# A change to a kernel

A Trainium2 kernel in Tile for eight cores. Each change is traced through the code before it is run; then its result is given, and at the end why.

## The reference

~~~python
import numpy as np
import jax
import jax.numpy as jnp
def _softmax(x, axis=-1):
    return jax.nn.softmax(x, axis=axis)
def _gelu(x):
    return jax.nn.gelu(x, approximate=True)
def _silu(x):
    return jax.nn.silu(x)
def _sigmoid(x):
    return jax.nn.sigmoid(x)
def _layernorm(x, axis=-1, eps=1e-05):
    m = jnp.mean(x, axis=axis, keepdims=True)
    v = jnp.var(x, axis=axis, keepdims=True)
    return (x - m) / jnp.sqrt(v + eps)
def _scatter_add(tgt, idx, src, axis=0):
    return tgt.at[idx].add(src)
def _segment_sum(src, seg, n):
    return jax.ops.segment_sum(src, seg, n)
kernel_name = 'mk_macaron_d1_jaxref_r8_4dd77e'
def setup_float32(seed: int=0):
    np.random.seed(seed)
    _w = jnp.asarray
    def _L0_attn_setup():
        import jax, jax.numpy as jnp
        import numpy as np
        from math import sqrt
        HEADS = 16
        MODEL_DIM = 128
        DIM_PER_HEAD = MODEL_DIM // HEADS
        MAX_REL_POS = 32
        ROPE_BASE = 10000.0
        NEG_INF = -1e+18
        def _rope_cos_sin(seq_len, dim):
            inv_freq = 1.0 / ROPE_BASE ** (jnp.arange(0, dim, 2, dtype=jnp.float32) / dim)
            t = jnp.arange(seq_len, dtype=jnp.float32)
            ang = jnp.outer(t, inv_freq)
            return (jnp.cos(ang), jnp.sin(ang))
        def _apply_rotary_interleave(x, cos, sin):
            B, H, L, D = x.shape
            x_ = x.reshape(B, H, L, D // 2, 2)
            xe, xo = (x_[..., 0], x_[..., 1])
            c = cos[None, None, :, :]
            s = sin[None, None, :, :]
            oe = xe * c - xo * s
            oo = xe * s + xo * c
            return jnp.stack([oe, oo], axis=-1).reshape(B, H, L, D)
        key = jax.random.key(0)
        ks = jax.random.split(key, 6)
        B, L = (2, 128)
        scale = 0.02
        x = jax.random.normal(ks[0], (B, L, MODEL_DIM), dtype=jnp.float32)
        w_q = jax.random.normal(ks[1], (MODEL_DIM, MODEL_DIM), dtype=jnp.float32) * scale
        w_k = jax.random.normal(ks[2], (MODEL_DIM, MODEL_DIM), dtype=jnp.float32) * scale
        w_v = jax.random.normal(ks[3], (MODEL_DIM, MODEL_DIM), dtype=jnp.float32) * scale
        w_o = jax.random.normal(ks[4], (MODEL_DIM, MODEL_DIM), dtype=jnp.float32) * scale
        rel_emb = jax.random.normal(ks[5], (2 * MAX_REL_POS + 1, DIM_PER_HEAD), dtype=jnp.float32) * scale
        return {'x': x, 'w_q': w_q, 'w_k': w_k, 'w_v': w_v, 'w_o': w_o, 'rel_emb': rel_emb}
    _L0_attn_in = _L0_attn_setup()
    def _L0_ffn_setup():
        import jax, jax.numpy as jnp
        import numpy as np
        NUM_EXPERTS = 8
        HIDDEN = 128
        FFN = 512
        BATCH = 2
        SEQ = 256
        key = jax.random.key(0)
        k_x, k_g, k_u, k_d = jax.random.split(key, 4)
        scale_in = 1.0 / np.sqrt(HIDDEN)
        scale_mid = 1.0 / np.sqrt(FFN)
        return {'hidden_states': jax.random.normal(k_x, (BATCH, SEQ, HIDDEN), dtype=jnp.float32), 'Wg': jax.random.normal(k_g, (NUM_EXPERTS, HIDDEN, FFN), dtype=jnp.float32) * scale_in, 'Wu': jax.random.normal(k_u, (NUM_EXPERTS, HIDDEN, FFN), dtype=jnp.float32) * scale_in, 'Wd': jax.random.normal(k_d, (NUM_EXPERTS, FFN, HIDDEN), dtype=jnp.float32) * scale_mid}
    _L0_ffn_in = _L0_ffn_setup()
    _d = {'L0_attn_x': _L0_attn_in['x'], 'L0_attn_w_q': _L0_attn_in['w_q'], 'L0_attn_w_k': _L0_attn_in['w_k'], 'L0_attn_w_v': _L0_attn_in['w_v'], 'L0_attn_w_o': _L0_attn_in['w_o'], 'L0_attn_rel_emb': _L0_attn_in['rel_emb'], 'L0_ffn_Wg': _L0_ffn_in['Wg'], 'L0_ffn_Wu': _L0_ffn_in['Wu'], 'L0_ffn_Wd': _L0_ffn_in['Wd']}
    _x0 = _d['L0_attn_x']
    _d['L0_attn_x'] = jax.random.normal(jax.random.fold_in(jax.random.key(0), 1), (8, 512, 128), dtype=_x0.dtype)
    del _x0
    return _d
def reference_float32(L0_attn_x, L0_attn_w_q, L0_attn_w_k, L0_attn_w_v, L0_attn_w_o, L0_attn_rel_emb, L0_ffn_Wg, L0_ffn_Wu, L0_ffn_Wd):
    def _L0_attn_ref(x, w_q, w_k, w_v, w_o, rel_emb):
        import jax, jax.numpy as jnp
        import numpy as np
        from math import sqrt
        HEADS = 16
        MODEL_DIM = 128
        DIM_PER_HEAD = MODEL_DIM // HEADS
        MAX_REL_POS = 32
        ROPE_BASE = 10000.0
        NEG_INF = -1e+18
        def _rope_cos_sin(seq_len, dim):
            inv_freq = 1.0 / ROPE_BASE ** (jnp.arange(0, dim, 2, dtype=jnp.float32) / dim)
            t = jnp.arange(seq_len, dtype=jnp.float32)
            ang = jnp.outer(t, inv_freq)
            return (jnp.cos(ang), jnp.sin(ang))
        def _apply_rotary_interleave(x, cos, sin):
            B, H, L, D = x.shape
            x_ = x.reshape(B, H, L, D // 2, 2)
            xe, xo = (x_[..., 0], x_[..., 1])
            c = cos[None, None, :, :]
            s = sin[None, None, :, :]
            oe = xe * c - xo * s
            oo = xe * s + xo * c
            return jnp.stack([oe, oo], axis=-1).reshape(B, H, L, D)
        B, L, _ = x.shape
        def shape(t):
            return t.reshape(B, L, HEADS, DIM_PER_HEAD).transpose(0, 2, 1, 3)
        q = shape(x @ w_q.T)
        k = shape(x @ w_k.T)
        v = shape(x @ w_v.T)
        cos, sin = _rope_cos_sin(L, DIM_PER_HEAD)
        q = _apply_rotary_interleave(q, cos, sin)
        k = _apply_rotary_interleave(k, cos, sin)
        q = q / sqrt(DIM_PER_HEAD)
        scores = jnp.einsum('bhqd,bhkd->bhqk', q, k)
        pos = jnp.arange(L)
        rel_idx = jnp.clip(pos[None, :] - pos[:, None], -MAX_REL_POS, MAX_REL_POS) + MAX_REL_POS
        rel = rel_emb[rel_idx]
        scores = scores + jnp.einsum('bhqd,qkd->bhqk', q, rel)
        causal = jnp.tril(jnp.ones((L, L), dtype=bool))
        scores = jnp.where(causal[None, None], scores, NEG_INF)
        attn = jax.nn.softmax(scores, axis=-1)
        ctx = jnp.einsum('bhqk,bhkd->bhqd', attn, v)
        ctx = ctx + jnp.einsum('bhqk,qkd->bhqd', attn, rel)
        out = ctx.transpose(0, 2, 1, 3).reshape(B, L, MODEL_DIM) @ w_o.T
        return out
    def _L0_ffn_ref(hidden_states, Wg, Wu, Wd):
        import jax, jax.numpy as jnp
        import numpy as np
        NUM_EXPERTS = 8
        HIDDEN = 128
        FFN = 512
        BATCH = 2
        SEQ = 256
        B, S, H = hidden_states.shape
        x = hidden_states.reshape(-1, H)
        def expert_step(acc, w):
            wg, wu, wd = w
            h = jax.nn.silu(x @ wg) * (x @ wu)
            return (acc + h @ wd, None)
        acc, _ = jax.lax.scan(expert_step, jnp.zeros_like(x), (Wg, Wu, Wd))
        return acc.reshape(B, S, H)
    x = L0_attn_x
    x = x + 0.5 * _L0_ffn_ref(_layernorm(x, axis=-1), L0_ffn_Wg, L0_ffn_Wu, L0_ffn_Wd)
    x = x + _L0_attn_ref(_layernorm(x, axis=-1), L0_attn_w_q, L0_attn_w_k, L0_attn_w_v, L0_attn_w_o, L0_attn_rel_emb)
    x = x + 0.5 * _L0_ffn_ref(_layernorm(x, axis=-1), L0_ffn_Wg, L0_ffn_Wu, L0_ffn_Wd)
    return x
_drawn_inputs = setup_float32
def setup_float32(seed=0):
    import zlib
    import numpy as np
    out = dict(_drawn_inputs(seed))
    spreads = {}
    factors = {'L0_attn_w_q': 8.0,
     'L0_attn_w_k': 8.0,
     'L0_attn_w_v': 8.0,
     'L0_attn_w_o': 8.0,
     'L0_attn_rel_emb': 8.0}
    for name, (base, spread) in spreads.items():
        noise = np.random.default_rng([zlib.crc32(name.encode()), seed]).standard_normal(out[name].shape)
        drawn = base * np.exp(spread * noise) if base else spread * noise
        out[name] = jnp.asarray(drawn.astype(out[name].dtype))
    for name, factor in factors.items():
        out[name] = (out[name] * factor).astype(out[name].dtype)
    return out
def setup_inputs():
    return {k: jnp.asarray(v).astype(jnp.bfloat16) for k, v in setup_float32(0).items()}
def reference(**inputs):
    out = reference_float32(**{k: v.astype(jnp.float32) for k, v in inputs.items()})
    return jax.tree.map(lambda v: v.astype(jnp.bfloat16), out)
~~~

## The kernel

This version passes the check below.

~~~python
import numpy as np
import ml_dtypes
import concourse.bass as bass
from concourse import mybir
ACT = mybir.ActivationFunctionType
ALU = mybir.AluOpType
BF = mybir.dt.bfloat16
F32 = mybir.dt.float32
I32 = mybir.dt.int32
L, C, H, D, E, F = 512, 128, 16, 8, 8, 512
NB = L // 128
HL = L // 2
def input_shard_spec():
    return {"L0_attn_x": (("core_a", "core_b", "hbm"), None, None)}
def _bf(a):
    return np.ascontiguousarray(a).astype(ml_dtypes.bfloat16)
def _consts():
    p = np.arange(128)
    d, j4, c4, h16 = p % 8, (p // 8) % 4, p // 32, p // 8
    inv = 1.0 / 10000.0 ** (np.arange(0, D, 2) / D)
    iv = inv[d // 2]
    angk = np.arange(L)[None, :] * iv[:, None]
    trigk = np.stack([np.cos(angk), np.sin(angk)], 1)
    qc = np.arange(128)
    pos = 16 * (qc // 4)[None, :] + 4 * c4[:, None] + (qc % 4)[None, :]
    angq = pos * iv[:, None]
    trigq = np.stack([np.cos(angq), np.sin(angq)], 1)
    trig = np.concatenate([trigq.reshape(128, 256), trigk.reshape(128, 1024)], 1)
    m4 = (j4[:, None] == np.arange(4)[None, :]) * 1.0
    sel = np.zeros((128, 4, 32))
    for c in range(4):
        for q in range(4):
            for dd in range(8):
                sel[32 * c + 8 * q + dd, c, dd] = 1.0
    bsel = np.zeros((128, 128))
    for i in range(4):
        bsel[32 * i + 8, 32 * i:32 * i + 32] = 1.0
    a1 = np.zeros((128, 64))
    for j in range(32):
        a1[32 - j, j] += 1.0
        a1[0, j] -= 1.0
        a1[j + 1, 32 + j] += 1.0
        a1[0, 32 + j] -= 1.0
    same_d = d[:, None] == d[None, :]
    repk = np.stack([same_d & (h16[:, None] == (4 * g + j4)[None, :]) for g in range(4)], 1) * 1.0
    repq = np.stack([same_d & (c4[:, None] == c4[None, :]) & (j4[:, None] == j) for j in range(4)], 1) * 1.0
    cb = np.concatenate([sel.reshape(128, 128), bsel, a1, repk.reshape(128, 512), repq.reshape(128, 512)], 1)
    return _bf(np.eye(128)), _bf(cb), m4.astype(np.float32), trig.astype(np.float32)
def kernel(tc, ins, outs):
    nc = tc.nc
    PE, DVE, SC, GP, SP = nc.tensor, nc.vector, nc.scalar, nc.gpsimd, nc.sync
    id_np, cb_np, cf_np, trig_np = _consts()
    id_d = nc.inline_tensor(id_np, name="cst_id")
    cb_d = nc.inline_tensor(cb_np, name="cst_bf")
    cf_d = nc.inline_tensor(cf_np, name="cst_f32")
    trig_d = nc.inline_tensor(trig_np, name="cst_trig")
    x_d = ins["L0_attn_x"]
    out_d = outs[0]
    WR = 272
    d_r = nc.dram_tensor("scr_r", [128 * WR], BF)
    d_t = nc.dram_tensor("scr_t", [128 * 1280], BF)
    d_j = nc.dram_tensor("scr_j", [256], BF)
    with tc.sbuf_pool(name="cst", bufs=1) as cst, tc.sbuf_pool(name="wrk", bufs=1) as wrk, tc.sbuf_pool(name="rot", bufs=3) as rot, tc.psum_pool(name="ps", bufs=1) as ps:
        x0 = cst.tile([128, NB, C], BF, name="x0")
        ident = cst.tile([128, 128], BF, name="ident")
        wg = cst.tile([128, E, F], BF, name="wg")
        wu = cst.tile([128, E, F], BF, name="wu")
        wd = cst.tile([128, E, 4, C], BF, name="wd")
        cb = cst.tile([128, cb_np.shape[1]], BF, name="cb")
        m4 = cst.tile([128, 4], F32, name="m4")
        trig = cst.tile([128, 1280], F32, name="trig")
        wqkvo = cst.tile([128, 4, C], BF, name="wqkvo")
        rel = cst.tile([33, D], BF, name="rel")
        rel0 = cst.tile([128, D], BF, name="rel0")
        zero = cst.tile([128, 1280], BF, name="zero")
        GP.memset(zero[:], 0.0)
        SP.dma_start(out=x0[:], in_=x_d[0].rearrange("(b p) c -> p b c", p=128))
        SC.dma_start(out=ident[:], in_=id_d[:, :])
        def ld(eng, t, nm, e0, e1):
            if nm == "Wd":
                eng.dma_start(out=t[:, e0:e1], in_=ins["L0_ffn_Wd"][e0:e1].rearrange("e (j p) c -> p e j c", p=128))
            else:
                eng.dma_start(out=t[:, e0:e1], in_=ins["L0_ffn_" + nm][e0:e1].rearrange("e p f -> p e f"))
        ld(SP, wg, "Wg", 0, 1)
        ld(SC, wu, "Wu", 0, 1)
        ld(SP, wd, "Wd", 0, 1)
        ld(SC, wu, "Wu", 1, 2)
        for e0, e1 in ((1, 2), (2, 4), (4, 6), (6, 8)):
            ld(SP, wg, "Wg", e0, e1)
            if e0 > 1:
                ld(SP, wu, "Wu", e0, e1)
            ld(SP, wd, "Wd", e0, e1)
            if e0 == 2:
                SP.dma_start(out=rel[:], in_=ins["L0_attn_rel_emb"][0:33, :])
                SP.dma_start(out=cb[:], in_=cb_d[:, :])
                for i, n in enumerate("qkvo"):
                    SP.dma_start(out=wqkvo[:, i, :], in_=ins[f"L0_attn_w_{n}"][:, :])
        SP.dma_start(out=m4[:], in_=cf_d[:, :])
        SP.dma_start(out=rel0[:], in_=ins["L0_attn_rel_emb"][0:1, :].to_broadcast([128, D]))
        SP.dma_start(out=trig[:], in_=trig_d[:, :])
        SP.dma_start(out=d_r[:].rearrange("(p f) -> p f", p=128), in_=zero[:, 0:WR])
        SP.dma_start(out=d_t[:].rearrange("(p f) -> p f", p=128), in_=zero[:])
        sel = cb[:, 0:128].rearrange("p (c r) -> p c r", c=4)
        bsel, a1 = cb[:, 128:256], cb[:, 256:320]
        repk = cb[:, 320:832].rearrange("p (g m) -> p g m", g=4)
        repq = cb[:, 832:1344].rearrange("p (g m) -> p g m", g=4)
        trigq = trig[:, 0:256].rearrange("p (t q) -> p t q", t=2)
        trigk = trig[:, 256:1280].rearrange("p (t l) -> p t l", t=2)
        wT = cst.tile([128, 5, C], BF, name="wT")
        wop = cst.tile([128, 4, C], BF, name="wop")
        rw = cst.tile([128, WR], BF, name="rw")
        tw = cst.tile([128, 1280], BF, name="tw")
        vs = cst.tile([128, NB, H, 32], BF, name="vs")
        warm = cst.tile([128, 8], F32, name="warm")
        GP.memset(warm[:], 0.0)
        mhalf = cst.tile([128, 2], F32, name='mhalf')
        GP.memset(mhalf[:], -0.5)
        SC.activation(warm[:], warm[:], ACT.Silu)
        def s_tile(nm):
            return ps.tile([128, 2, 512], F32, name=nm, tag="s", bufs=3)
        def y_tile(nm, shape=(128, 512), dt=F32):
            return ps.tile(list(shape), dt, name=nm, tag="y", bufs=2)
        def layernorm(xs, b0, nm, xT, tp):
            st = wrk.tile([128, 2, 6], F32, name=f"st{nm}")
            mv = wrk.tile([128, 2, 2], F32, name=f"mv{nm}")
            hv = wrk.tile([128, 2], F32, name=f"hv{nm}")
            tt = wrk.tile([128, 2], F32, name=f"nt{nm}")
            ri = wrk.tile([128, 2], I32, name=f"ri{nm}")
            rs = ri[:].bitcast(F32)
            xh = wrk.tile([128, 2, C], BF, name=f"xh{nm}")
            for b in range(2):
                DVE.bn_stats(out=st[:, b], in_=xs[:, b0 + b])
                DVE.bn_aggr(out=mv[:, b], in_=st[:, b])
            GP.tensor_scalar(hv[:], mv[:, :, 1], 1e-5, None, ALU.add)
            GP.tensor_tensor(rs, hv[:], mhalf[:], ALU.pow)
            for b in range(2):
                DVE.tensor_scalar(xh[:, b], xs[:, b0 + b], mv[:, b, 0:1], rs[:, b:b + 1], ALU.subtract, ALU.mult)
                PE.transpose(tp[:, b * 128:(b + 1) * 128], xh[:, b], ident[:])
            SC.copy(out=xT, in_=tp[:, 0:HL])
        def ffn_stream(xT, y, nm):
            pend = []
            started = [False, False]
            left = [E * 4 * 2] * 2
            def down():
                if not pend:
                    return
                h, e, js, hs = pend.pop()
                for jj, j in enumerate(js):
                    for hi, hf in enumerate(hs):
                        for b in range(2):
                            left[hf] -= 1
                            col = (jj * len(hs) + hi) * HL + b * 128
                            PE.matmul(y[hf][:, b * 128:(b + 1) * 128], lhsT=h[:, col:col + 128], rhs=wd[:, e, j], start=not started[hf], stop=left[hf] < 2, skip_group_check=True)
                            started[hf] = True
            def step(e, js, hs):
                p = s_tile("p" + nm)
                for w, t in ((wg, 0), (wu, 1)):
                    for jj, j in enumerate(js):
                        n = len(hs) * HL
                        PE.matmul(p[:, t, jj * n:(jj + 1) * n], lhsT=w[:, e, j * 128:(j + 1) * 128], rhs=xT[:, hs[0] * HL:hs[0] * HL + n], start=jj == 0, stop=True, skip_group_check=True)
                s = rot.tile([128, 512], BF, name="s" + nm, tag="fs")
                h = rot.tile([128, 512], BF, name="h" + nm, tag="fh")
                SC.activation(s[:], p[:, 0], ACT.Silu)
                DVE.tensor_tensor(h[:], p[:, 1], s[:], ALU.mult)
                down()
                pend.append((h, e, js, hs))
            return step, down
        def prep_weights():
            wps = ps.tile([128, 4, C], BF, name="wps", tag="s", bufs=3)
            for i in range(3):
                PE.transpose(wps[:, i], wqkvo[:, i], ident[:])
            DVE.tensor_scalar(wT[:, 0], wps[:, 0], float(D) ** -0.5, None, ALU.mult)
            DVE.tensor_copy(wT[:, 2], wps[:, 1])
            DVE.tensor_copy(wT[:, 4], wps[:, 2])
            yield
            for k in (0, 2):
                src = wT[:, k].rearrange("p (a t) -> p a t", t=2)
                dst = wT[:, k + 1].rearrange("p (a t) -> p a t", t=2)
                GP.tensor_scalar(dst[:, :, 0], src[:, :, 1], -1.0, None, ALU.mult)
                GP.tensor_copy(dst[:, :, 1], src[:, :, 0])
            wopad = wrk.tile([128, H, 32], BF, name="wopad")
            GP.memset(wopad[:], 0.0)
            GP.tensor_copy(wopad[:, :, 0:D], wqkvo[:, 3].rearrange("p (h d) -> p h d", h=H))
            GP.memset(vs[:], 0.0)
            GP.memset(vs[:, :, :, D:D + 1], 1.0)
            yield
            wps = ps.tile([128, 4, C], BF, name="wps2", tag="s", bufs=3)
            for g in range(4):
                PE.transpose(wps[:, g], wopad[:, 4 * g:4 * g + 4].rearrange("p a b -> p (a b)"), ident[:])
            SC.copy(out=wop[:], in_=wps[:])
            yield
            relrep = wrk.tile([33, 16, D], BF, name="relrep")
            GP.tensor_copy(relrep[:], rel[:].unsqueeze(1).to_broadcast([33, 16, D]))
            pr = s_tile("pr")
            PE.matmul(pr[:, 0, 0:32], lhsT=relrep[:].rearrange("p a b -> p (a b)"), rhs=a1[0:33, 32:64], start=True, stop=True)
            PE.matmul(pr[0:32, 1, 0:D], lhsT=a1[0:33, 0:32], rhs=rel[:], start=True, stop=True)
            xr = wrk.tile([128, 32], BF, name="xr")
            DVE.tensor_copy(xr[:], pr[:, 0, 0:32])
            xj = wrk.tile([32, D], BF, name="xj")
            DVE.tensor_copy(xj[:], pr[0:32, 1, 0:D])
            SP.dma_start(out=d_j[:].rearrange("(j d) -> j d", d=D), in_=xj[:])
            SP.dma_start(out=bass.AP(d_r, 113, [[8 * WR + 1, 16], [WR, 8], [1, 32]]), in_=xr[:])
            SP.dma_start(out=bass.AP(d_t, 0, [[1288, 128], [1, 256]]), in_=bass.AP(d_j, 0, [[0, 128], [1, 256]]))
            SP.dma_start(out=rw[:], in_=d_r[:].rearrange("(p f) -> p f", p=128))
            SP.dma_start(out=tw[:], in_=d_t[:].rearrange("(p f) -> p f", p=128))
            yield
        qbd = [cst.tile([128, 4, 4, 64], BF, name=f"qbd{i}") for i in range(2)]
        qb4 = [cst.tile([128, 4, 4, 64], BF, name=f"qb4{i}") for i in range(2)]
        ktr = cst.tile([128, 4, L], BF, name="ktr")
        x1 = cst.tile([128, NB, C], F32, name="x1")
        x2 = cst.tile([128, NB, C], F32, name="x2")
        xTa = [cst.tile([128, HL], BF, name=f"xTa{i}") for i in range(2)]
        xTc = cst.tile([128, L], BF, name="xTc")
        def prep_attn(hf):
            t0 = hf * HL
            tp = ps.tile([128, 512], BF, name="tpa", tag="s", bufs=3)
            layernorm(x1, 2 * hf, f"n{hf}", xTa[hf][:], tp)
            yield
            xT = xTa[hf]
            xc = xT[:].rearrange("p (n c q) -> p c n q", c=4, q=4)
            pq = s_tile("pq")
            for t in range(2):
                PE.matmul(pq[:, 1, t * HL:(t + 1) * HL], lhsT=wT[:, 2 + t], rhs=xT[:], start=t == 0, stop=True, skip_group_check=True)
            for t in range(2):
                for g in range(4):
                    for c in range(4):
                        PE.matmul(pq[32 * c:32 * c + 32, 0, (t * 4 + g) * 64:(t * 4 + g + 1) * 64], lhsT=wT[:, t, 32 * g:32 * g + 32], rhs=xc[:, c], start=t == 0 and g == 0, stop=True, skip_group_check=True)
            tk = rot.tile([128, 2, HL], F32, name="tk", tag="tk", bufs=2)
            DVE.tensor_tensor(tk[:], pq[:, 1].rearrange("p (t l) -> p t l", t=2), trigk[:, :, t0:t0 + HL], ALU.mult)
            kT = rot.tile([128, HL], BF, name="kT", tag="kT", bufs=2)
            DVE.tensor_tensor(kT[:], tk[:, 0], tk[:, 1], ALU.add)
            tq = rot.tile([128, 2, 4, 64], F32, name="tq", tag="tk", bufs=2)
            for t in range(2):
                DVE.tensor_tensor(tq[:, t], pq[:, 0, t * 256:(t + 1) * 256].rearrange("p (g q) -> p g q", g=4), trigq[:, t, hf * 64:hf * 64 + 64].unsqueeze(1).to_broadcast([128, 4, 64]), ALU.mult)
            qc = rot.tile([128, 4, 64], BF, name="qc", tag="qc", bufs=2)
            DVE.tensor_tensor(qc[:], tq[:, 0], tq[:, 1], ALU.add)
            yield
            for j in range(4):
                DVE.tensor_scalar(qbd[hf][:, j], qc[:], m4[:, j:j + 1], None, ALU.mult)
            pk = s_tile("pk")
            for g in range(4):
                PE.matmul(pk[:, g // 2, (g % 2) * HL:(g % 2 + 1) * HL], lhsT=repk[:, g], rhs=kT[:], start=g % 2 == 0, stop=True, skip_group_check=True)
            SC.copy(out=ktr[:, :, t0:t0 + HL], in_=pk[:].rearrange("p a (g l) -> p (a g) l", g=2))
            yield
            pb = s_tile("pb")
            for j in range(4):
                PE.matmul(pb[:, j // 2, (j % 2) * 256:(j % 2 + 1) * 256], lhsT=repq[:, j], rhs=qc[:].rearrange("p g q -> p (g q)"), start=j % 2 == 0, stop=True, skip_group_check=True)
            DVE.tensor_tensor(
                qb4[hf][:].rearrange("p j g (n q) -> p (j g n) q", q=4),
                pb[:].rearrange("p a (m q) -> p (a m) q", q=4),
                m4[:].unsqueeze(1).to_broadcast([128, 256, 4]),
                ALU.mult,
            )
            yield
            pv = s_tile("pv")
            for b in range(2):
                PE.matmul(pv[:, 0, b * 128:(b + 1) * 128], lhsT=xT[:, b * 128:(b + 1) * 128], rhs=wT[:, 4], start=b == 0, stop=True, skip_group_check=True)
            for b in range(2):
                DVE.tensor_tensor(vs[:, 2 * hf + b, :, 0:D], pv[:, 0, b * 128:(b + 1) * 128].rearrange("p (h d) -> p h d", d=D), rel0[:].unsqueeze(1).to_broadcast([128, H, D]), ALU.add)
            yield
        def scores(qb, kb):
            hf, w = qb // 2, (qb % 2) * 32
            pt = rot.tile([128, 4, H, 32], BF, name="pt", tag="pt", bufs=4)
            bs = range(8) if kb == qb else (range(2) if kb == qb - 1 else ())
            for pr in range(2):
                S = s_tile("S")
                Sv = S[:].rearrange("p c (g j q) -> p c g j q", g=4, j=4)
                for g in range(4):
                    for ci in range(2):
                        c = 2 * pr + ci
                        r = slice(32 * c, 32 * c + 32)
                        PE.matmul(Sv[:, ci, g], lhsT=ktr[r, g, kb * 128:kb * 128 + 128], rhs=qbd[hf][r, :, g, w:w + 32], start=g == 0, stop=g == 3 and not bs, skip_group_check=True)
                for b in bs:
                    c0 = (144 if kb == qb else 16) - 16 * b
                    for ci in range(2):
                        c = 2 * pr + ci
                        r = slice(32 * c, 32 * c + 32)
                        PE.matmul(Sv[:, ci, :, :, 4 * b:4 * b + 4], lhsT=rw[r, c0:c0 + 128], rhs=qb4[hf][r, :, :, w + 4 * b:w + 4 * b + 4].rearrange("p j g q -> p g j q"), start=False, stop=b == bs[-1], skip_group_check=True)
                ph = pt[:, 2 * pr:2 * pr + 2].rearrange("p c h q -> p c (h q)")
                SC.activation(ph, S[:], ACT.Exp)
                if kb == qb:
                    for ci in range(2):
                        c = 2 * pr + ci
                        GP.affine_select(pt[:, c].rearrange("p h (b q) -> p h b q", q=4), pt[:, c].rearrange("p h (b q) -> p h b q", q=4), [[0, 16], [16, 8], [1, 4]], ALU.is_ge, 0.0, base=4 * c, channel_multiplier=-1)
            return pt, bs
        class Query:
            def __init__(self, qb):
                self.qb = qb
                self.ctx = y_tile("ctx", (128, 4, 128))
                self.rb = y_tile("rb", (128, 8, H, 4))
                self.rstart = [True] * 4
            def accumulate(self, kb, pt, bs):
                qb, ctx, rb = self.qb, self.ctx, self.rb
                for g in range(4):
                    for i in range(4):
                        h = 4 * g + i
                        PE.matmul(ctx[32 * i:32 * i + 32, g].rearrange("p (b c q) -> p c b q", c=4, q=4), lhsT=vs[:, kb, h], rhs=pt[:, :, h].rearrange("p c (b q) -> p c b q", q=4), start=kb == 0 and g == 0, stop=False, skip_group_check=True)
                for m in range(len(bs) * 4):
                    b, c = m // 4, m % 4
                    t0 = (4 * m + (0 if kb == qb else 128)) * D
                    PE.matmul(rb[32 * c:32 * c + 32, b], lhsT=tw[:, t0:t0 + 32], rhs=pt[:, c, :, 4 * b:4 * b + 4], start=self.rstart[c], stop=kb == qb, skip_group_check=True)
                    self.rstart[c] = False
            def finish(self):
                qb, ctx, rb = self.qb, self.ctx, self.rb
                mm = rot.tile([128, 8, H, 4], BF, name="mm", tag="mm", bufs=2)
                DVE.tensor_tensor(mm[:].rearrange("p b h q -> p (b h) q"), rb[:].rearrange("p b h q -> p (b h) q"), m4[:].unsqueeze(1).to_broadcast([128, 128, 4]), ALU.mult)
                for c in range(4):
                    for i in range(4):
                        PE.matmul(
                            ctx[32 * i:32 * i + 32].rearrange("p g (b c q) -> p g b c q", c=4, q=4)[:, :, :, c, :],
                            lhsT=sel[:, c],
                            rhs=mm[:].rearrange("p b (g i) q -> p i g b q", i=4)[:, i],
                            start=False, stop=c == 3, skip_group_check=True,
                        )
                cs = rot.tile([128, 512], BF, name="cs", tag="cs", bufs=2)
                DVE.tensor_copy(cs[:], ctx[:].rearrange("p g q -> p (g q)"))
                la = s_tile("la")
                PE.matmul(la[:, 0], lhsT=bsel, rhs=cs[:], start=True, stop=True)
                rl = rot.tile([128, 512], F32, name="rl", tag="rl", bufs=2)
                DVE.reciprocal(rl[:], la[:, 0])
                cn = rot.tile([128, 4, 128], BF, name="cn", tag="cn", bufs=2)
                DVE.tensor_tensor(cn[:].rearrange("p g q -> p (g q)"), cs[:], rl[:], ALU.mult)
                for g in range(4):
                    PE.matmul(la[:, 1, 0:C], lhsT=cn[:, g], rhs=wop[:, g], start=g == 0, stop=g == 3)
                DVE.tensor_tensor(x2[:, qb], la[:, 1, 0:C], x1[:, qb], ALU.add)
        def run(gen, n=1):
            for _ in range(n):
                next(gen, None)
        with tc.manual_schedule(engines={mybir.EngineType.Activation}):
            xT1 = cst.tile([128, L], BF, name="xT1")
            for hf in range(2):
                tp = ps.tile([128, 512], BF, name="tp1", tag="s", bufs=3)
                layernorm(x0, 2 * hf, f"a{hf}", xT1[:, hf * HL:(hf + 1) * HL], tp)
            y = [y_tile(f"y1{hf}") for hf in range(2)]
            step, flush = ffn_stream(xT1, y, "a")
            pw = prep_weights()
            for e in range(4):
                for j in range(4):
                    step(e, [j], [0, 1])
                    if e >= 2:
                        run(pw)
            def evict(hf, dst, src):
                DVE.scalar_tensor_tensor(dst[:, 2 * hf:2 * hf + 2].rearrange("p b c -> p (b c)"), y[hf][:, 0:HL], 0.5, src[:, 2 * hf:2 * hf + 2].rearrange("p b c -> p (b c)"), ALU.mult, ALU.add)
            for e in range(4, 8):
                for j in range(0, 4, 2):
                    step(e, [j, j + 1], [0])
            pa = [prep_attn(0), prep_attn(1)]
            first = True
            for e in range(4, 8):
                for j in range(0, 4, 2):
                    step(e, [j, j + 1], [1])
                    if first:
                        evict(0, x1, x0)
                        first = False
                    else:
                        run(pa[0])
            flush()
            evict(1, x1, x0)
            run(pa[0], 9)
            units = [(qb, kb) for qb in range(NB) for kb in range(qb + 1)]
            pend, qs = None, {}
            def consume(p):
                (qb, kb), pt, bs = p
                if kb == 0:
                    qs[qb] = Query(qb)
                qs[qb].accumulate(kb, pt, bs)
                if kb == qb:
                    qs[qb].finish()
                    if qb == 1:
                        tp = ps.tile([128, 512], BF, name="tpc", tag="s", bufs=3)
                        layernorm(x2, 0, "c0", xTc[:, 0:HL], tp)
            for n, (qb, kb) in enumerate(units):
                r = scores(qb, kb)
                if pend:
                    consume(pend)
                pend = ((qb, kb),) + r
                if n < 3:
                    run(pa[1], 2)
            consume(pend)
            tp = ps.tile([128, 512], BF, name="tpc", tag="s", bufs=3)
            layernorm(x2, 2, "c1", xTc[:, HL:L], tp)
            yo = cst.tile([128, NB, C], BF, name="yo")
            y = [y_tile(f"y2{hf}") for hf in range(2)]
            step, flush = ffn_stream(xTc, y, "b")
            for hf in range(2):
                for e in range(8):
                    for j in range(0, 4, 2):
                        step(e, [j, j + 1], [hf])
                        if hf == 1 and e == 0 and j == 0:
                            evict(0, yo, x2)
            flush()
            evict(1, yo, x2)
        every = cst.tile([128, 8, NB * C], BF, name="every")
        with tc.collective(replica_groups=[list(range(8))], shared_outs=[every[:]], sems=1) as cc:
            (recv,) = cc.sems
            cc.remote_dma_broadcast_einops(every[:], yo[:].rearrange("p b c -> p (b c)"), remote_sem=recv, repeat="R p f -> S p R f")
            cc.wait_inc(recv, 16, acquire=[every[:]])
        for r in range(8):
            eng = nc.sync if r % 2 == 0 else nc.scalar
            eng.dma_start(out=out_d[r].rearrange("(b p) c -> p b c", p=128), in_=every[:, r].rearrange("p (b c) -> p b c", b=NB))
~~~

## The check

Each version is built for the chip and then run in the instruction-level simulator with its race detector on. The run must end, and the outputs must be finite and agree with the reference within bounds. A version can fail by a data race, a semaphore race, a deadlock, NaN or inf, wrong values, a read of memory that it has not written, or a refusal by the build. The simulator fills memory that was never written with NaN and refuses most reads of bytes that still belong to an earlier tile. Tile gives a tile its slot at its first write; tiles of one tag take their slots in the order in which the code first writes them, while other ready work may be reordered; a deadlock over slots is found when the kernel is built.

## Change 1, to the kernel above

~~~diff
--- before.py
+++ after.py
@@ -32,9 +32,13 @@
         for q in range(4):
             for dd in range(8):
                 sel[32 * c + 8 * q + dd, c, dd] = 1.0
-    bsel = np.zeros((128, 128))
+    p36 = np.zeros((128, 128))
     for i in range(4):
-        bsel[32 * i + 8, 32 * i:32 * i + 32] = 1.0
+        for dd in range(8):
+            p36[32 * i + dd, 8 * i + dd] = 1.0
+        p36[32 * i + 8, 32 + i] = 1.0
+    k, cc, bb, q4 = np.ogrid[0:128, 0:4, 0:8, 0:4]
+    caus = (16 * bb + 4 * cc + q4 >= k) * 1.0
     a1 = np.zeros((128, 64))
     for j in range(32):
         a1[32 - j, j] += 1.0
@@ -44,7 +48,7 @@
     same_d = d[:, None] == d[None, :]
     repk = np.stack([same_d & (h16[:, None] == (4 * g + j4)[None, :]) for g in range(4)], 1) * 1.0
     repq = np.stack([same_d & (c4[:, None] == c4[None, :]) & (j4[:, None] == j) for j in range(4)], 1) * 1.0
-    cb = np.concatenate([sel.reshape(128, 128), bsel, a1, repk.reshape(128, 512), repq.reshape(128, 512)], 1)
+    cb = np.concatenate([sel.reshape(128, 128), p36, a1, repk.reshape(128, 512), repq.reshape(128, 512), caus.reshape(128, 128)], 1)
     return _bf(np.eye(128)), _bf(cb), m4.astype(np.float32), trig.astype(np.float32)
 def kernel(tc, ins, outs):
     nc = tc.nc
@@ -73,8 +77,13 @@
         rel = cst.tile([33, D], BF, name="rel")
         rel0 = cst.tile([128, D], BF, name="rel0")
         zero = cst.tile([128, 1280], BF, name="zero")
-        GP.memset(zero[:], 0.0)
-        SP.dma_start(out=x0[:], in_=x_d[0].rearrange("(b p) c -> p b c", p=128))
+        mhalf = cst.tile([128, 2], F32, name="mhalf")
+        junk = cst.tile([128, 2], F32, name="junk")
+        GP.memset(mhalf[:], -0.5)
+        GP.memset(junk[:], 1.0)
+        GP.tensor_tensor(junk[:, 0:1], junk[:, 0:1], mhalf[:, 0:1], ALU.pow)
+        for hf in range(2):
+            SP.dma_start(out=x0[:, 2 * hf:2 * hf + 2], in_=x_d[0, hf * HL:(hf + 1) * HL].rearrange("(b p) c -> p b c", p=128))
         SC.dma_start(out=ident[:], in_=id_d[:, :])
         def ld(eng, t, nm, e0, e1):
             if nm == "Wd":
@@ -98,44 +107,40 @@
         SP.dma_start(out=m4[:], in_=cf_d[:, :])
         SP.dma_start(out=rel0[:], in_=ins["L0_attn_rel_emb"][0:1, :].to_broadcast([128, D]))
         SP.dma_start(out=trig[:], in_=trig_d[:, :])
-        SP.dma_start(out=d_r[:].rearrange("(p f) -> p f", p=128), in_=zero[:, 0:WR])
-        SP.dma_start(out=d_t[:].rearrange("(p f) -> p f", p=128), in_=zero[:])
         sel = cb[:, 0:128].rearrange("p (c r) -> p c r", c=4)
-        bsel, a1 = cb[:, 128:256], cb[:, 256:320]
+        p36, a1 = cb[:, 128:164], cb[:, 256:320]
         repk = cb[:, 320:832].rearrange("p (g m) -> p g m", g=4)
         repq = cb[:, 832:1344].rearrange("p (g m) -> p g m", g=4)
+        caus = cb[:, 1344:1472].rearrange("p (c q) -> p c q", c=4)
         trigq = trig[:, 0:256].rearrange("p (t q) -> p t q", t=2)
         trigk = trig[:, 256:1280].rearrange("p (t l) -> p t l", t=2)
-        wT = cst.tile([128, 5, C], BF, name="wT")
-        wop = cst.tile([128, 4, C], BF, name="wop")
+        wT = cst.tile([128, 6, C], BF, name="wT")
         rw = cst.tile([128, WR], BF, name="rw")
         tw = cst.tile([128, 1280], BF, name="tw")
         vs = cst.tile([128, NB, H, 32], BF, name="vs")
         warm = cst.tile([128, 8], F32, name="warm")
-        GP.memset(warm[:], 0.0)
-        mhalf = cst.tile([128, 2], F32, name='mhalf')
-        GP.memset(mhalf[:], -0.5)
+        DVE.memset(warm[:], 0.0)
         SC.activation(warm[:], warm[:], ACT.Silu)
         def s_tile(nm):
             return ps.tile([128, 2, 512], F32, name=nm, tag="s", bufs=3)
-        def y_tile(nm, shape=(128, 512), dt=F32):
-            return ps.tile(list(shape), dt, name=nm, tag="y", bufs=2)
-        def layernorm(xs, b0, nm, xT, tp):
+        def y_tile(nm, tag, shape=(128, 512)):
+            return ps.tile(list(shape), F32, name=nm, tag=tag, bufs=1)
+        def layernorm(xs, b0, nm, xT, tp, defer=False):
             st = wrk.tile([128, 2, 6], F32, name=f"st{nm}")
             mv = wrk.tile([128, 2, 2], F32, name=f"mv{nm}")
             hv = wrk.tile([128, 2], F32, name=f"hv{nm}")
-            tt = wrk.tile([128, 2], F32, name=f"nt{nm}")
-            ri = wrk.tile([128, 2], I32, name=f"ri{nm}")
-            rs = ri[:].bitcast(F32)
+            rs = wrk.tile([128, 2], F32, name=f"rs{nm}")
             xh = wrk.tile([128, 2, C], BF, name=f"xh{nm}")
             for b in range(2):
                 DVE.bn_stats(out=st[:, b], in_=xs[:, b0 + b])
                 DVE.bn_aggr(out=mv[:, b], in_=st[:, b])
-            GP.tensor_scalar(hv[:], mv[:, :, 1], 1e-5, None, ALU.add)
-            GP.tensor_tensor(rs, hv[:], mhalf[:], ALU.pow)
+            DVE.tensor_scalar(hv[:], mv[:, :, 1], 1e-5, None, ALU.add)
+            GP.tensor_tensor(rs[:], hv[:], mhalf[:], ALU.pow)
             for b in range(2):
                 DVE.tensor_scalar(xh[:, b], xs[:, b0 + b], mv[:, b, 0:1], rs[:, b:b + 1], ALU.subtract, ALU.mult)
                 PE.transpose(tp[:, b * 128:(b + 1) * 128], xh[:, b], ident[:])
+            if defer:
+                return lambda: SC.copy(out=xT, in_=tp[:, 0:HL])
             SC.copy(out=xT, in_=tp[:, 0:HL])
         def ffn_stream(xT, y, nm):
             pend = []
@@ -167,27 +172,22 @@
             return step, down
         def prep_weights():
             wps = ps.tile([128, 4, C], BF, name="wps", tag="s", bufs=3)
-            for i in range(3):
+            for i in range(4):
                 PE.transpose(wps[:, i], wqkvo[:, i], ident[:])
             DVE.tensor_scalar(wT[:, 0], wps[:, 0], float(D) ** -0.5, None, ALU.mult)
             DVE.tensor_copy(wT[:, 2], wps[:, 1])
-            DVE.tensor_copy(wT[:, 4], wps[:, 2])
+            DVE.tensor_copy(wT[:, 4:6], wps[:, 2:4])
             yield
             for k in (0, 2):
                 src = wT[:, k].rearrange("p (a t) -> p a t", t=2)
                 dst = wT[:, k + 1].rearrange("p (a t) -> p a t", t=2)
                 GP.tensor_scalar(dst[:, :, 0], src[:, :, 1], -1.0, None, ALU.mult)
                 GP.tensor_copy(dst[:, :, 1], src[:, :, 0])
-            wopad = wrk.tile([128, H, 32], BF, name="wopad")
-            GP.memset(wopad[:], 0.0)
-            GP.tensor_copy(wopad[:, :, 0:D], wqkvo[:, 3].rearrange("p (h d) -> p h d", h=H))
+            GP.memset(zero[:], 0.0)
+            SP.dma_start(out=d_r[:].rearrange("(p f) -> p f", p=128), in_=zero[:, 0:WR])
+            SP.dma_start(out=d_t[:].rearrange("(p f) -> p f", p=128), in_=zero[:])
             GP.memset(vs[:], 0.0)
             GP.memset(vs[:, :, :, D:D + 1], 1.0)
-            yield
-            wps = ps.tile([128, 4, C], BF, name="wps2", tag="s", bufs=3)
-            for g in range(4):
-                PE.transpose(wps[:, g], wopad[:, 4 * g:4 * g + 4].rearrange("p a b -> p (a b)"), ident[:])
-            SC.copy(out=wop[:], in_=wps[:])
             yield
             relrep = wrk.tile([33, 16, D], BF, name="relrep")
             GP.tensor_copy(relrep[:], rel[:].unsqueeze(1).to_broadcast([33, 16, D]))
@@ -214,8 +214,11 @@
         def prep_attn(hf):
             t0 = hf * HL
             tp = ps.tile([128, 512], BF, name="tpa", tag="s", bufs=3)
-            layernorm(x1, 2 * hf, f"n{hf}", xTa[hf][:], tp)
-            yield
+            fin = layernorm(x1, 2 * hf, f"n{hf}", xTa[hf][:], tp, True)
+            yield
+            yield
+            yield
+            fin()
             xT = xTa[hf]
             xc = xT[:].rearrange("p (n c q) -> p c n q", c=4, q=4)
             pq = s_tile("pq")
@@ -279,15 +282,14 @@
                 ph = pt[:, 2 * pr:2 * pr + 2].rearrange("p c h q -> p c (h q)")
                 SC.activation(ph, S[:], ACT.Exp)
                 if kb == qb:
-                    for ci in range(2):
-                        c = 2 * pr + ci
-                        GP.affine_select(pt[:, c].rearrange("p h (b q) -> p h b q", q=4), pt[:, c].rearrange("p h (b q) -> p h b q", q=4), [[0, 16], [16, 8], [1, 4]], ALU.is_ge, 0.0, base=4 * c, channel_multiplier=-1)
+                    pc = pt[:, 2 * pr:2 * pr + 2]
+                    DVE.tensor_tensor(pc, pc, caus[:, 2 * pr:2 * pr + 2].unsqueeze(2).to_broadcast([128, 2, H, 32]), ALU.mult)
             return pt, bs
         class Query:
             def __init__(self, qb):
                 self.qb = qb
-                self.ctx = y_tile("ctx", (128, 4, 128))
-                self.rb = y_tile("rb", (128, 8, H, 4))
+                self.ctx = y_tile("ctx", "c", (128, 4, 128))
+                self.rb = y_tile("rb", "r", (128, 8, H, 4))
                 self.rstart = [True] * 4
             def accumulate(self, kb, pt, bs):
                 qb, ctx, rb = self.qb, self.ctx, self.rb
@@ -314,15 +316,20 @@
                         )
                 cs = rot.tile([128, 512], BF, name="cs", tag="cs", bufs=2)
                 DVE.tensor_copy(cs[:], ctx[:].rearrange("p g q -> p (g q)"))
-                la = s_tile("la")
-                PE.matmul(la[:, 0], lhsT=bsel, rhs=cs[:], start=True, stop=True)
-                rl = rot.tile([128, 512], F32, name="rl", tag="rl", bufs=2)
-                DVE.reciprocal(rl[:], la[:, 0])
-                cn = rot.tile([128, 4, 128], BF, name="cn", tag="cn", bufs=2)
-                DVE.tensor_tensor(cn[:].rearrange("p g q -> p (g q)"), cs[:], rl[:], ALU.mult)
+                la = ps.tile([128, 512], F32, name="la", tag="r", bufs=1)
+                lv = la[:, 0:144].rearrange("p (g m) -> p g m", g=4)
                 for g in range(4):
-                    PE.matmul(la[:, 1, 0:C], lhsT=cn[:, g], rhs=wop[:, g], start=g == 0, stop=g == 3)
-                DVE.tensor_tensor(x2[:, qb], la[:, 1, 0:C], x1[:, qb], ALU.add)
+                    PE.matmul(lv[:, g], lhsT=cs[:, 128 * g:128 * g + 128], rhs=p36, start=g == 0, stop=True, skip_group_check=True)
+                rl = rot.tile([128, 4, 4], F32, name="rl", tag="rl", bufs=2)
+                DVE.reciprocal(rl[:], lv[:, :, 32:36])
+                cn = rot.tile([128, H, D], BF, name="cn", tag="cn", bufs=2)
+                DVE.tensor_tensor(cn[:].rearrange("p (g i) d -> p g i d", g=4), lv[:, :, 0:32].rearrange("p g (i d) -> p g i d", i=4), rl[:].unsqueeze(3).to_broadcast([128, 4, 4, D]), ALU.mult)
+                lt = la[:, 256:320].bitcast(BF)
+                PE.transpose(lt, cn[:].rearrange("p h d -> p (h d)"), ident[:])
+                ct = rot.tile([128, 128], BF, name="ct", tag="ct", bufs=2)
+                DVE.tensor_copy(ct[:], lt)
+                PE.matmul(la[:, 384:512], lhsT=ct[:], rhs=wT[:, 5], start=True, stop=True, skip_group_check=True)
+                DVE.tensor_tensor(x2[:, qb], la[:, 384:512], x1[:, qb], ALU.add)
         def run(gen, n=1):
             for _ in range(n):
                 next(gen, None)
@@ -331,7 +338,7 @@
             for hf in range(2):
                 tp = ps.tile([128, 512], BF, name="tp1", tag="s", bufs=3)
                 layernorm(x0, 2 * hf, f"a{hf}", xT1[:, hf * HL:(hf + 1) * HL], tp)
-            y = [y_tile(f"y1{hf}") for hf in range(2)]
+            y = [y_tile(f"y1{hf}", "cr"[hf]) for hf in range(2)]
             step, flush = ffn_stream(xT1, y, "a")
             pw = prep_weights()
             for e in range(4):
@@ -380,7 +387,7 @@
             tp = ps.tile([128, 512], BF, name="tpc", tag="s", bufs=3)
             layernorm(x2, 2, "c1", xTc[:, HL:L], tp)
             yo = cst.tile([128, NB, C], BF, name="yo")
-            y = [y_tile(f"y2{hf}") for hf in range(2)]
+            y = [y_tile(f"y2{hf}", "cr"[hf]) for hf in range(2)]
             step, flush = ffn_stream(xTc, y, "b")
             for hf in range(2):
                 for e in range(8):
~~~

### Trace

1. Hunks in the diff's order.
- `_consts`: `bsel` becomes `p36` (same 128 columns of `cb`), and `caus` is appended as columns 1344:1472.
- Head of the kernel: `mhalf` moves up, `junk` is added with an early GP `pow`, and the `x0` load is split in two.
- The zero fills of `d_r`/`d_t` move into `prep_weights`. `wT` grows to 6 planes and `wop` goes. `warm` is set by DVE.
- PSUM tag "y" (bufs 2) becomes tags "c" and "r" (bufs 1 each).
- `layernorm`: `rs` is a plain F32 tile, `hv` moves to DVE, and `defer` returns the `SC.copy` as a closure.
- `prep_weights`: four transposes, and one yield fewer.
- `prep_attn`: three yields and `fin()` stand where one yield stood.
- `scores`: the GP `affine_select` becomes a DVE multiply by `caus`.
- `Query` and `finish`: new tags; `la` moves to tag "r", with a selecting matmul, a transpose and one output matmul.
- Both sites that make `y` tiles pass `"cr"[hf]`.

2. Constants. Offsets: 128 + 128 + 64 + 512 + 512 = 1344, plus 128 = 1472. `a1` at 256:320 and `repk` at 320 are unmoved. `p36 = cb[:, 128:164]` covers columns 0..35 of its block: 8i+dd for i, dd gives 0..31, and 32+i gives 32..35. `caus` has shape (128,4,8,4), true where 16b+4c+q >= k, the same predicate as `base=4 * c, channel_multiplier=-1` with steps 16 and 1.

3. Causal multiply. `pc` is [128,2,16,32] and `caus` broadcast at dim 2 matches; both are SBUF bf16 starting at partition 0. Could inf times 0 give NaN at masked places? Weights of std 0.16 over 128 normalised features give q, k of std about 1.8, so scores have std of about 3.3, far under the exponent of about 88 where exp overflows. Finite.

4. PSUM space. Tag "s" is 3 × 2 banks, "c" 1, "r" 1: 8 banks, the full 16 KiB per partition. Does `la` on tag "r" with one slot block against `rb`? In `finish`, the last reader of `rb` is the `mm` multiply, which comes before the first write of `la`; the next query's `rb` is written only in a later `accumulate`, after `x2[:, qb]` has read `la`. `y1` tiles are released by `evict(0)` and `evict(1)`, both coded before the first `ctx` write. `y21` on "r" follows the last `la`. Orders are consistent.

5. Bits inside `la` (one bank). g=0 has start and clears the bank's bits; g=1..3 write disjoint 36-column ranges whose bits are clear, so they overwrite. `rl` and `cn` read `lv` before the transpose, which depends on `cn`. The Trainium skill says a 2-byte transpose clears the bank's bits and overwrites; 128 unit-step bf16 columns from word 256 are whole aligned pairs. `ct` then takes `lt`, and the last matmul has start at columns 384:512. Nothing accumulates across these clears.

6. Algebra of `finish`. `lv[q, g, 8i+d]` is ctx row 32i+d, and column 32+i is row 32i+8, the sum from `vs[:, :, :, D:D + 1]`. `cn` at (4g+i)*8+d is the natural model index. `wT[:, 5]` is the transpose of `w_o` ([in, out]), so `ct.T @ wT5` is `ctx @ w_o.T`. `DVE.tensor_tensor` for `cn` has one PSUM input and one SBUF input, three free dims. Right.

7. `prep_weights` now has three yields and eight `run(pw)` calls, so it finishes. `GP.memset(zero[:], 0.0)` precedes both DMA fills, and the fills precede the `xr` scatter in code on the same tensors. The later `rw` reload depends on that scatter in the same way as before, through tracked DRAM accesses.

8. Deferred copy in `prep_attn(0)`. ACT runs in code order. `tp` is written on call 1 (after step 2 of the second stream); `fin` comes on call 4 (after step 5). Meanwhile steps 3, 4 and 5 each need an "s" slot while `tp` holds one. Does step 5 hang? Slots come from a free pool, so step 5 can take the slot that step 3 released after its `Silu` and multiply; `tp` need not be freed. Two slots rotate. For `prep_attn(1)`, only the two `S` tiles of n=1 come between. No cycle is found.

9. Count of generator calls. The yields of `prep_attn` were 5: layernorm, qc, ktr, qb4, vs. There are now 7: three after layernorm, then qc, ktr, qb4, vs. `pa[0]` gets seven calls in the loop (eight steps less the first) plus `run(pa[0], 9)`: it completes. `pa[1]` is driven only by `if n < 3: run(pa[1], 2)`, which is 6 calls:
- n=0: call 1 (layernorm), call 2 (empty).
- n=1: call 3 (empty), call 4 (`fin`, `pq`, `kT`, `qc`).
- n=2: call 5 (`qbd[1]`, `ktr` for keys 256..511), call 6 (`pb`, `qb4[1]`).
The seventh call, which would run `pv` and `DVE.tensor_tensor(vs[:, 2 * hf + b, :, 0:D], ...)` for hf=1, is never made; no hunk changes the loop and no later line advances `pa[1]`. With the old 5 yields, 6 calls were enough.

10. Consequence. `vs[:, 2:4, :, 0:D]` keeps what `GP.memset(vs[:], 0.0)` wrote; column D holds 1. So those bytes are written, and no uninitialised read occurs. Units (2,2), (3,2) and (3,3) multiply `pt` by zero values while the ones column still counts these keys in the denominator. Queries 256..511 lose v and `rel0` of keys 256..511. For block 2 the diagonal block, and for block 3 two blocks, drop out: a large share of a context of order one. `w_o` at std 0.16 over 128 inputs passes that on at a similar size to `x2`, and the second FFN carries it on. All stays finite, since sums are positive.

11. Remaining places. `junk` and `mhalf` are set before the `pow`; `warm` is set on DVE before `Silu`. `rs` is F32 written by GP and read as a [P,1] scalar. `yo`, the broadcast and the stores are untouched.

12. Weighing. Step 8 is the riskiest scheduling point, but a free pool closes it. The missing seventh call of step 9 is certain on every schedule and yields finite, wrong rows 256..511 in each shard. The forecast is a build and run that end, with values out of bounds.

Verdict before the run: it gives wrong values (chance of passing: 4 in 100).

### Result

The version gave wrong values.

~~~text
AssertionError: relative error 2.952809e-01 > 2e-2
assert 0.2952808700614086 < 0.02
~~~

## Trying a fix

Step 9 found the fault and step 10 its effect: `if n < 3:` gives `pa[1]` six calls where seven are needed. The zeros left in `vs[:, 2:4, :, 0:D]` put the relative error at 2.952809e-01 against 2e-2. One more round, at n=3, supplies call 7.

~~~diff
--- before.py
+++ after.py
@@ -382,5 +382,5 @@
                     consume(pend)
                 pend = ((qb, kb),) + r
-                if n < 3:
+                if n < 4:
                     run(pa[1], 2)
             consume(pend)
~~~

Call 7 at n=3 writes `pv` and blocks 2 and 3 of `vs`; the first read, unit (2,2), is consumed at n=6. Call 8 only ends the generator. `pv` takes an "s" slot after the `tpc` transposes, whose `SC.copy` is already coded, and DVE releases it, so no cycle is seen. `pa[0]` and `pw` complete. A small risk is a value fault in the new `finish` that the large error hid. Chance of passing: 92 in 100.

The patched version passed the check.

The run confirms that one more round of calls closes the fault: the patched version passes the check, though it was not run on a chip. The patch cures the fault and gives up no part of the change. Dropping one of the two empty stages in `prep_attn` would also fit the six calls, at the price of an earlier `fin()`. No run tested the other hunks alone, so none is proven by itself.

## Why change 1 failed

Python's generator rule decides the case: `run` calls `next(gen, None)`, so a stage of `prep_attn` is emitted only if a call reaches it, and neither a stage left over nor a call too many raises an error. Before the change, 5 yields against 6 calls protected these lines. A chip would be harmed too, since the instructions are absent from the program (not run).

The trace in hindsight. The forecast was right. Steps 9 and 10 decided it, and both hold. Recounted: 7 calls reach `pa[0]` in the loop, then 9 more; 8 calls reach `prep_weights`, with 3 yields. The patched version keeps the deferred copy and the new `la` layout, so its pass supports steps 4, 5 and 8 for the build and simulator, though not for a chip.

To carry over. When a change adds or moves a `yield` in a generator that is advanced a fixed number of times, recount the calls of every driver against the yields. Code after the last `yield` needs one call more. A shortfall silently omits every stage that no call reaches, and a buffer zeroed beforehand can make the omission show only as finite wrong values.
